# A change to a kernel

A Trainium2 kernel in raw Bass. Each change is traced through the code before it is run; then its result is given, and at the end why.

## The inputs

From the reference program:

~~~python
kernel_name = 'mk_conv_seq_d4_conv_nchw512_r2_d4b286'
~~~

The reference program's inputs, by name, type and shape:

~~~text
x: float32 [1, 256, 32, 32]
L0_conv_w_qkv: float32 [384, 256]
L0_conv_w_proj: float32 [256, 128]
L0_conv_b_proj: float32 [256]
L0_conv_pos_bias: float32 [1, 8, 16, 16]
L0_conv_gamma: float32 [256]
L0_conv_beta: float32 [256]
L1_conv_gn_gamma: float32 [256]
L1_conv_gn_beta: float32 [256]
L1_conv_wq: float32 [256, 256]
L1_conv_bq: float32 [256]
L1_conv_wk: float32 [256, 256]
L1_conv_bk: float32 [256]
L1_conv_wv: float32 [256, 256]
L1_conv_bv: float32 [256]
L1_conv_wo: float32 [256, 256]
L1_conv_bo: float32 [256]
L2_conv_gamma: float32 [256]
L2_conv_beta: float32 [256]
L2_conv_w_qkv: float32 [768, 256]
L2_conv_b_qkv: float32 [768]
L2_conv_w_proj: float32 [256, 256]
L2_conv_b_proj: float32 [256]
L3_conv_Wq: float32 [128, 256]
L3_conv_bq: float32 [128]
L3_conv_Wk: float32 [128, 256]
L3_conv_bk: float32 [128]
L3_conv_Wv: float32 [256, 256]
L3_conv_bv: float32 [256]
L3_conv_Ws: float32 [32, 256]
L3_conv_bs: float32 [32]
L3_conv_We: float32 [32, 256]
L3_conv_be: float32 [32]
~~~

## The kernel

This version passes the check below. Parts that the changes do not touch are left out, as marked.

~~~python
from contextlib import ExitStack
import concourse.bass as bass
from concourse import mybir
F32 = mybir.dt.float32
F32R = mybir.dt.float32r
ALU = mybir.AluOpType
ACT = mybir.ActivationFunctionType
AX = mybir.AxisListType
P = 128
C = 256
KC = C // P
N = 1024
HALF = 512
NH = 8
TILES = N // P
DP = 32
LEAD = (16, 12, 12)
LAG = 2
STEPS = NH * TILES
E_BUFS = 4
LAYERS = 3
HEAD_DIM = (16, 32, 32)
POS_ROWS = 4
SPLIT_ROWS = tuple(3 * d + (POS_ROWS if d == 16 else 0) for d in HEAD_DIM)
SHIFT_ROW = P - 2
RING = 3
REC_PARTS = 8
NORM_GROUP = 8
EPS_LN = 1e-5
EPS_GN = (None, 1e5, 1e-5)
# ... lines 31 to 34 left out
RES = 16
W_COLS = (3 * 128 + C, 4 * C, 4 * C)
def attention_chain(nc, x, w0, w1, w2, w3, pos_bias, cols, row3, out):
    ctx = ExitStack()
    with ctx:
        def sb(name, shape, dt=F32):
            return ctx.enter_context(nc.sbuf_tensor(name, shape, dt))
        def sem(name):
            return ctx.enter_context(nc.semaphore(name))
        X = sb("X", [P, KC, N])
        XN = sb("XN", [P, KC, N])
# ... lines 46 to 52 left out
        V = sb("V", [P, TILES, NH * DP])
        E = sb("E", [P, E_BUFS, N])
# ... lines 55 to 59 left out
        W = [sb(f"W{l}", [P, KC, W_COLS[l]]) for l in range(LAYERS)]
# ... lines 61 to 93 left out
        XT = E[:, :, :].rearrange("p a n -> p (a n)")[:, 0:TILES * (C + 1)].rearrange("p (t c) -> p t c", t=TILES)
        QK = V
        QK_prod = pv_sb[:, :, :].rearrange("p a (t d) -> p (a t) d", d=P)
        QS = att[:, 0, 0:TILES * L3_DIM].rearrange("p (t d) -> p t d", t=TILES)
# ... lines 98 to 103 left out
        S = ctx.enter_context(nc.psum_tensor("S", [P, 2 * RING, HALF], F32))
        B = S[:, 0:RING, :]
        A = S[:, RING:2 * RING, :]
        PV = ctx.enter_context(nc.psum_tensor("PV", [P, HALF], F32))
        M = ctx.enter_context(nc.psum_tensor("M", [P, HALF], F32))
        B_PROJ, GAM, BET = [(0, 1), (12, 13), (24, 25)], [(2, 3), (14, 15), (26, 27)], [(4, 5), (16, 17), (28, 29)]
        BQ, BK, BV = [None, (6, 7), (18, 19)], [None, (8, 9), (20, 21)], [None, (10, 11), (22, 23)]
        BE = 30
# ... lines 112 to 143 left out
        UNITS = [[("q", 0, 0), ("q", 0, 1), ("k", 0, 0), ("k", 0, 1), ("v", 0, 4), ("v", 4, 4)]]
# ... lines 145 to 149 left out
        def qk_index(l, n):
            return QK0[l] + sum(x[0] != "v" for x in UNITS[l][:n])
        LATE = [{}] + 2 * [{2: 8, 4: 9, 6: 10, 8: 11}]
        STACK_DMAS = 6
        def stack_count(l):
            return 16 * STACK_DMAS * (l + 1)
        REC_LAYER = 3 * REC_PARTS + 3
        def rec_count(l, h):
            return l * REC_LAYER + (REC_PARTS * (h // 2 + 1) if h < 6 else 3 * REC_PARTS + (1 if h == 6 else 3))
        def score_unit(i):
            return i // (2 * TILES), i // 2 % TILES, i % 2
        PAIRS = STEPS // 2
        SUMS = PAIRS - 1
        def sum_count(l, j):
            return (l - 1) * SUMS + j + 1
        def den_count(l, h, part):
            return 2 * ((l - 1) * NH + h) + part + 1
        ROWS_STEP = (2, 4, 4)
        p0 = SPLIT_ROWS[0] - POS_ROWS
        QKS_BANK, XT_BANK = (0, 2), (4, 5)
        KE_BANK = (1, 3)
        FINAL = (0, 2, 4, 5)
        UNIT_ORDER = (0, 2, 1, 3)
        QUARTER = HALF // 2
        block = ctx.enter_context(nc.Block())
        def head_source(l, h):
            return (0, 16 * h) if l == 0 else (h // 4, DP * (h % 4))
        def load_stack(eng, l, h, operands="qk"):
            c, p = head_source(l, h)
            rows = HEAD_DIM[l]
            for name in operands:
                stack, parts = (q_stack, (qH, qH, qL)) if name == "q" else (k_stack, (kH, kL, kH))
                for blk, src in enumerate(parts):
                    eng.dma_start(stack[rows * blk:rows * (blk + 1), h, :].bitcast(F32),
                                  src[p:p + rows, c, :].bitcast(F32)).then_inc(stack_dma[h], 16)
        @block.sync
        def _(sp):
# ... lines 187 to 201 left out
            def shift_rows(l, h):
                n = l * NH + h
                sp.wait_ge(rows_used, 2 * (n + 1))
                for r, src in ((0, mH), (1, mL)):
                    row = SHIFT_ROW + r
                    sp.dma_start(q_stack[row:row + 1, h, :].bitcast(F32)
                                 .rearrange("o (t c) -> o t c", t=TILES),
                                 src[:, n % 2, :].bitcast(F32)).then_inc(shift_dma[n % 2], 16)
            for l in range(LAYERS):
                if l:
                    sp.wait_ge(b_done, 2 * STEPS * l)
                for part, name in enumerate("qk"):
                    sp.wait_ge(split_ready, QK0[l] + 2 * (part + 1))
# ... lines 215 to 228 left out
        def _(pool):
# ... lines 230 to 279 left out
            for l in range(LAYERS):
# ... lines 281 to 296 left out
                for j in range(PAIRS):
                    if j < SUMS:
                        g, h, q = l * STEPS + 2 * j, j // 4, j % 4
                        pool.wait_ge(e_ready, 2 * (g + 2))
                        if done:
# ... lines 302 to 305 left out
                    if j >= 15 and j % 8 in (7, 0):
                        pool.wait_ge(sum_ready, sum_count(l, min(j, SUMS - 1)))
                        normalise(l, j // 4 - 3)
                        done += 1
# ... lines 310 to 312 left out
        def _(act):
# ... lines 314 to 318 left out
            def link(ins):
                chain[0] += 1
                ins.then_inc(act_chain, 1)
                act.wait_ge(act_chain, chain[0])
# ... lines 323 to 351 left out
            def probabilities(l, i):
                h, t, half = score_unit(i)
                g, v = l * STEPS + i // 2, 2 * l * STEPS + i
                if g >= E_BUFS and half == 0:
                    act.wait_ge(pv_done, g + 1 - E_BUFS)
                    if l:
                        act.wait_ge(sum_ready, sum_count(l, i // 4 - 2) if i >= 8 else (l - 1) * SUMS)
                act.wait_ge(b_done, v + 1)
                act.activation(E[:, g % E_BUFS, HALF * half:HALF * (half + 1)], B[:, v % RING, :],
                               ACT.Exp).then_inc(e_ready, 1)
            def sums_out(h):
                act.wait_ge(pv_done, TILES * (h + 1))
                if h:
                    act.wait_ge(gathered, h)
                act.activation(sums_sb[:, :], PV[:, :], ACT.Copy).then_inc(sums_ready, 1)
            def pv_out(h):
                r, slot = 64 * (h % 2), h // 2 % 2
                act.wait_ge(gathered, h + 1)
                if h >= 4:
                    act.wait_ge(rec_ready, rec_count(0, h - 4))
                    act.wait_ge(att_ready, 2 * (h - 3))
                if h < NH - 1:
                    act.activation(den_sb[r:r + 64, slot, :], M[64:128, :], ACT.Copy).then_inc(pv_used, 1)
                act.activation(pv_sb[r:r + 64, slot, :], M[0:64, :], ACT.Copy).then_inc(pv_used, 1 if h < NH - 1 else 2)
            def odd_numerators(l, h):
                n = l * NH + h
                act.wait_ge(pv_done, TILES * (n + 1))
                act.wait_ge(pv_used, 2 * n)
                act.activation(odd_num, PV[64:128, :], ACT.Copy).then_inc(odd_ready, 1)
            def odd_denominators(l, h):
                act.wait_ge(den_done, den_count(l, h, 1))
                act.activation(odd_den[:, :], M[64:128, :], ACT.Copy).then_inc(odd_ready, 1)
            for l in range(LAYERS):
# ... lines 385 to 402 left out
                for n in range(len(UNITS[l])):
                    if l == 0 and n == 4:
                        act.wait_ge(v_ones, 1)
                    project_out(l, n)
                for s in range(0, STEPS, 2):
                    h = s // TILES - 1
                    if s % TILES == 0 and s and l == 0:
# ... lines 410 to 436 left out
            def key_out(half):
                cs = slice(HALF * half, HALF * (half + 1))
                act.wait_ge(ke_done, half + 1)
                act.activation(Ke[:, cs], S[L3_DIM:2 * L3_DIM, KE_BANK[half], :], ACT.Identity,
                               bias=col[L3_DIM:2 * L3_DIM, BE:BE + 1]).then_inc(ke_used, 1)
                act.activation(ke_stack[:, cs], S[0:L3_STACK, KE_BANK[half], :], ACT.Identity,
                               bias=col[0:L3_STACK, BE:BE + 1]).then_inc(ke_used, 1)
            key_out(0)
            key_out(1)
            act.wait_ge(max_ready, 1)
            for c in range(KC):
                act.activation(energy[:, c, :], M[:, P + L3_DIM * c:P + L3_DIM * (c + 1)], ACT.Exp,
                               bias=esum[:, 0, c:c + 1], accum_out=esum[:, 1, c:c + 1]).then_inc(en_exp, 1)
            for u in (1, 3):
                act.wait_ge(vo_done, u + 1)
                act.activation(XN[:, u // 2, HALF:N], S[:, FINAL[u], :], ACT.Copy).then_inc(fin_act, 1)
        @block.vector
        def _(dve):
            chain = [0]
            def link(ins):
                chain[0] += 1
                ins.then_inc(dve_chain, 1)
                dve.wait_ge(dve_chain, chain[0])
            dve.memset(q_stack[:, 0:NH // 2, :].bitcast(F32), 0.0).then_inc(stacks_clear, 1)
            dve.wait_ge(pos_dma, 16)
            pv_rows = pos_v[:, :, :].rearrange("p (y two) x -> p y two x", two=2)
            tmp_rows = pos_t[:, :, :].rearrange("p (y two) x -> p y two x", two=2)
            link(dve.tensor_scalar(pos_t[:, 0:RES, :], pos_in[:, :, :], 0.25, None, ALU.mult))
            link(dve.tensor_scalar(pos_t[:, RES:2 * RES, :], pos_in[:, :, :], 0.75, None, ALU.mult))
            quarter, most = pos_t[:, 0:RES, :], pos_t[:, RES:2 * RES, :]
            link(dve.tensor_tensor(pv_rows[:, 1:RES, 0, :], most[:, 1:RES, :], quarter[:, 0:RES - 1, :], ALU.add))
            link(dve.tensor_tensor(pv_rows[:, 0:RES - 1, 1, :], most[:, 0:RES - 1, :], quarter[:, 1:RES, :], ALU.add))
            link(dve.tensor_copy(pv_rows[:, 0, 0, :], pos_in[:, 0, :]))
            link(dve.tensor_copy(pv_rows[:, RES - 1, 1, :], pos_in[:, RES - 1, :]))
            pos_x = pos.rearrange("p (y x two) -> p y x two", y=2 * RES, two=2)
            link(dve.tensor_scalar(pos_t[:, :, :], pos_v[:, :, :], 0.25, None, ALU.mult))
            link(dve.scalar_tensor_tensor(out=pos_x[:, :, 1:RES, 0], in0=pos_v[:, :, 1:RES], scalar=0.75,
                                          in1=pos_t[:, :, 0:RES - 1], op0=ALU.mult, op1=ALU.add))
            link(dve.scalar_tensor_tensor(out=pos_x[:, :, 0:RES - 1, 1], in0=pos_v[:, :, 0:RES - 1], scalar=0.75,
                                          in1=pos_t[:, :, 1:RES], op0=ALU.mult, op1=ALU.add))
            link(dve.tensor_copy(pos_x[:, :, 0, 0], pos_v[:, :, 0]))
            link(dve.tensor_copy(pos_x[:, :, RES - 1, 1], pos_v[:, :, RES - 1]))
            dve.tensor_copy(posH[:, :], pos).then_inc(pos_ready, 1)
            dve.wait_ge(pos_ready, 1)
            dve.tensor_tensor(posL[:, :], pos, posH[:, :].bitcast(F32), ALU.subtract).then_inc(pos_ready, 1)
            dve.wait_ge(cols_in, 16)
            def split(l, n):
                kind, c, half = UNITS[l][n]
                i = qk_index(l, n)
                cols_ = slice(HALF * half, HALF * (half + 1))
                dve.wait_ge(proj_used, UNIT0[l] + n + 1)
                if n not in LATE[l].values():
                    dve.tensor_copy((qH if kind == "q" else kH)[:, c, cols_], q_full[:, i % 4, :]).then_inc(high_ready, 1)
                    dve.wait_ge(high_ready, 4 * l + n + 1)
                dve.tensor_tensor((qL if kind == "q" else kL)[:, c, cols_], q_full[:, i % 4, :],
                                  (qH if kind == "q" else kH)[:, c, cols_].bitcast(F32),
                                  ALU.subtract).then_inc(split_ready, 1)
            def maxima(l, i):
                h, t, half = score_unit(i)
                n, u = l * NH + h, 2 * l * STEPS + i
                dve.wait_ge(a_done, u + 1)
                if t == 0 and half == 0 and n >= 2:
                    dve.wait_ge(negmax_ready, n - 1)
                dve.tensor_reduce(max16[:, n % 2, half * TILES + t:half * TILES + t + 1],
                                  A[:, u % RING, :], AX.X, ALU.max, negate=True).then_inc(a_used, 1)
                if t == TILES - 1 and half == 1:
                    dve.wait_ge(a_used, u + 1)
                    if n >= 2:
                        dve.wait_ge(rows_done, n - 1)
                    dve.tensor_tensor(negmax[:, n % 2, :], max16[:, n % 2, 0:TILES],
                                      max16[:, n % 2, TILES:2 * TILES], ALU.min).then_inc(negmax_ready, 1)
            def max_rows(l, h):
                n = l * NH + h
                dve.wait_ge(rows_done, n + 1)
                if n >= 2:
                    dve.wait_ge(shift_dma[n % 2], 32 * (n // 2))
                dve.tensor_copy(mH[:, n % 2, :], M[0:TILES, 0:P]).then_inc(rows_used, 1)
                dve.wait_ge(rows_used, 2 * n + 1)
                dve.tensor_tensor(mL[:, n % 2, :], M[0:TILES, 0:P], mH[:, n % 2, :].bitcast(F32),
                                  ALU.subtract).then_inc(rows_used, 1)
            def even_numerators(l, h):
                n, r, slot = l * NH + h, 64 * (h % 2), h // 2 % 2
                dve.wait_ge(odd_ready, den_count(l, h, 0))
                dve.wait_ge(att_ready, 2 * (n - 3))
                if h == 3:
                    dve.wait_ge(att_tail, 2 * l)
                dve.tensor_tensor(pv_sb[r:r + 64, slot, :], PV[0:64, :], odd_num, ALU.add).then_inc(pv_used, 1)
            def even_denominators(l, h):
                n, r, slot = l * NH + h, 64 * (h % 2), h // 2 % 2
                dve.wait_ge(odd_ready, den_count(l, h, 1))
                dve.wait_ge(rec_ready, rec_count(l, h - 4) if h >= 4 else rec_count(l - 1, h + NH - 4))
                dve.tensor_tensor(den_sb[r:r + 64, slot, :], M[0:64, :], odd_den[:, :], ALU.add).then_inc(pv_used, 1)
            def reciprocals(l, pair, part):
                n = l * NH + 2 * pair
                if part == 0:
                    dve.wait_ge(pv_used, 2 * (n + 2))
                    dve.wait_ge(att_ready, 2 * n)
                    if l and pair == 0:
                        dve.wait_ge(att_tail, 2 * l)
                cs = slice(HALF // REC_PARTS * part, HALF // REC_PARTS * (part + 1))
                dve.reciprocal(rec_sb[:, cs], den_sb[:, pair % 2, cs]).then_inc(rec_ready, 1)
            def last_heads(l):
                n = l * NH + NH - 2
                dve.wait_ge(pv_used, 2 * (n + 1))
                dve.wait_ge(att_ready, 2 * (n - 1))
                dve.reciprocal(rec_sb[0:64, :], den_sb[0:64, 1, :]).then_inc(rec_ready, 1)
                if l:
                    even_numerators(l, NH - 1)
                    even_denominators(l, NH - 1)
                    dve.wait_ge(pv_used, 2 * (n + 2))
                else:
                    dve.wait_ge(gathered, NH)
                dve.wait_ge(att_ready, 2 * n)
                for part in range(2):
                    cs = slice(QUARTER * part, QUARTER * (part + 1))
                    dve.reciprocal(rec_sb[64:128, cs], den_sb[64:128, 1, cs] if l else M[64:128, cs]).then_inc(rec_ready, 1)
                dve.wait_ge(pv_used, 2 * (n + 2))
                dve.wait_ge(rec_ready, REC_LAYER * (l + 1))
                for half in range(2):
                    src = slice(64 + DP * half, 64 + DP * half + DP)
                    dve.tensor_tensor(att[P - DP:P, KC - 1, HALF * half + QUARTER:HALF * (half + 1)],
                                      pv_sb[src, 1, QUARTER:HALF], rec_sb[src, QUARTER:HALF],
                                      ALU.mult).then_inc(att_tail, 1)
            def group_norm(l):
                g = gsmall
                dve.tensor_scalar(qbias[:, :], col[:, BQ[l][0]:BQ[l][1] + 1], float(HEAD_DIM[l]) ** -0.5, None,
                                  ALU.mult).then_inc(qbias_set, 1)
                dve.wait_ge(qbias_set, l)
                dve.wait_ge(stats_in, 4 * l)
                for c in range(KC):
                    dve.bn_aggr(mv[:, c, :], stats[:, c, :, :].rearrange("p a b -> p (a b)")).then_inc(stat_ready, 1)
                dve.wait_ge(stat_ready, 3 * l - 1)
                dve.wait_ge(stat_done, 2 * l - 1)
                link(dve.tensor_tensor(g[:, 1, :], mv[:, :, 0], M[:, 2:4], ALU.subtract))
                link(dve.tensor_tensor(g[:, 2, :], g[:, 1, :], g[:, 1, :], ALU.mult))
                dve.tensor_tensor(g[:, 3, :], g[:, 2, :], mv[:, :, 1], ALU.add).then_inc(stat_ready, 1)
                dve.wait_ge(sd_ready, l + 1)
                link(dve.reciprocal(g[:, 5, :], g[:, 4, :]))
                link(dve.tensor_tensor(g[:, 5, :], g[:, 5, :], col[:, GAM[l][0]:GAM[l][1] + 1], ALU.mult))
                link(dve.tensor_tensor(g[:, 6, :], g[:, 5, :], M[:, 2:4], ALU.mult))
                link(dve.tensor_tensor(g[:, 6, :], col[:, BET[l][0]:BET[l][1] + 1], g[:, 6, :], ALU.subtract))
                for u in UNIT_ORDER:
                    c, cs = u // 2, slice(HALF * (u % 2), HALF * (u % 2 + 1))
                    dve.tensor_scalar(XN[:, c, cs], X[:, c, cs], g[:, 5, c:c + 1], g[:, 6, c:c + 1],
                                      ALU.mult, ALU.add).then_inc(xn_ready, 1)
            def unit_stats(u):
                dve.bn_stats(stats[:, u // 2, u % 2, :],
                             X[:, u // 2, HALF * (u % 2):HALF * (u % 2 + 1)]).then_inc(stats_in, 1)
            for l in range(LAYERS):
                if l:
                    group_norm(l)
                n_units = len(UNITS[l])
                late = set(LATE[l].values())
                for n in range(n_units):
                    if UNITS[l][n][0] != "v" and n not in late:
                        split(l, n)
                for a in range(0, LEAD[l], 2):
                    for i in range(2 * a, 2 * a + 4):
                        maxima(l, i)
                    if a + 2 == TILES:
                        max_rows(l, 0)
                for s in range(0, STEPS, 2):
                    if l == 0 and s % TILES == ROWS_STEP[l] and s // TILES + 1 < NH:
                        max_rows(l, s // TILES + 1)
                    for i in range(2 * (s + LEAD[l]), min(2 * (s + LEAD[l]) + 4, 2 * STEPS)):
                        maxima(l, i)
                    if l and s and s % TILES == 0:
                        even_numerators(l, s // TILES - 1)
                    if l and s > TILES and s % TILES == 2:
                        even_denominators(l, s // TILES - 1)
                    if l and s % TILES == ROWS_STEP[l] and s // TILES + 1 < NH:
                        max_rows(l, s // TILES + 1)
                    for s1 in (s, s + 1):
                        after = s1 - LAG - (5 if l == 0 else 3)
                        pair, part = after // (2 * TILES) - 1, after % (2 * TILES)
                        if 0 <= pair and part < REC_PARTS:
                            reciprocals(l, pair, part)
                last_heads(l)
                if l == 0:
                    link(dve.tensor_copy(obias[:, :], col[:, B_PROJ[0][0]:B_PROJ[0][1] + 1]))
                else:
                    dve.wait_ge(vb_done, l)
                    link(dve.tensor_tensor(obias[:, :], M[:, 0:2], col[:, B_PROJ[l][0]:B_PROJ[l][1] + 1], ALU.add))
                for i, u in enumerate(UNIT_ORDER):
                    c, half = u // 2, u % 2
                    cs = slice(HALF * half, HALF * (half + 1))
                    dve.wait_ge(out_done, 4 * l + i + 1)
                    dve.scalar_tensor_tensor(out=X[:, c, cs], in0=S[:, u, :], scalar=obias[:, c:c + 1],
                                             in1=X[:, c, cs], op0=ALU.add, op1=ALU.add).then_inc(x_ready, 1)
                    if l == 1 and i:
                        dve.wait_ge(x_ready, 4 * l + i)
                        unit_stats(UNIT_ORDER[i - 1])
                dve.wait_ge(x_ready, 4 * (l + 1))
                if l == 1:
                    unit_stats(UNIT_ORDER[3])
                if l == 0:
                    for i, u in enumerate(UNIT_ORDER):
                        c, half = u // 2, u % 2
                        cs = slice(HALF * half, HALF * (half + 1))
                        dve.wait_ge(ln_done, half + 1)
                        dve.tensor_tensor(att[:, c, cs], X[:, c, cs], S[:, 4 + half, :], ALU.subtract).then_inc(ln_in, 1)
                    dve.wait_ge(sd_ready, 1)
                    dve.reciprocal(rstd8[:, 1, :], rstd8[:, 0, :]).then_inc(rstd_ready, 1)
                    dve.wait_ge(ln_in, 4)
                    for i, u in enumerate(UNIT_ORDER):
                        c, half = u // 2, u % 2
                        cs = slice(HALF * half, HALF * (half + 1))
                        dve.wait_ge(ln_done, 4 + half)
                        dve.tensor_tensor(X[:, c, cs], att[:, c, cs], B[:, half, :], ALU.mult).then_inc(ln_scaled, 1)
                        if i >= 2:
                            dve.wait_ge(ln_out, i - 1)
                            unit_stats(UNIT_ORDER[i - 2])
                    for i in (2, 3):
                        dve.wait_ge(ln_out, i + 1)
                        unit_stats(UNIT_ORDER[i])
            dve.wait_ge(row_in, 16)
            dve.tensor_reduce(fold[:, :], ident[:, :].rearrange("p (g d) -> p d g", d=L3_DIM), AX.X, ALU.add).then_inc(fold_set, 1)
            for t in range(TILES):
                b = t % 2
                dve.wait_ge(t_done, t + 1)
                dve.tensor_tensor(QK[:, t, :], S[:, QKS_BANK[b], 0:2 * P], bias3[:, 0:2 * P], ALU.add).then_inc(dve_chain, 1)
                chain[0] += 1
                dve.tensor_tensor(QS[:, t, :], S[:, QKS_BANK[b], 2 * P:L3_QKS], bias3[:, 2 * P:L3_QKS],
                                  ALU.add).then_inc(t_used, 1)
                dve.wait_ge(dve_chain, chain[0])
                link(dve.tensor_tensor(QK_prod[:, t, :], QK[:, t, 0:P], QK[:, t, P:2 * P], ALU.mult))
                dve.tensor_reduce(gate[:, 0, t:t + 1], QK_prod[:, t, :], AX.X, ALU.add).then_inc(gate_sums, 1)
            dve.wait_ge(gate_exp, 1)
            link(dve.tensor_scalar(gate[:, 2, :], gate[:, 1, :], 1.0, None, ALU.add))
            link(dve.reciprocal(gate[:, 3, :], gate[:, 2, :]))
            dve.wait_ge(t_used, TILES)
            dve.tensor_tensor(QS, QS, gate[:, 3, :].rearrange("p (t o) -> p t o", o=1).to_broadcast([P, TILES, L3_DIM]),
                              ALU.mult).then_inc(qs_ready, 1)
            dve.wait_ge(parts_done, 1)
            dve.tensor_copy(G_parts, PV[:, 0:C + 1]).then_inc(parts_used, 1)
            def key_low(half):
                cs = slice(HALF * half, HALF * (half + 1))
                mid = slice(L3_DIM, 2 * L3_DIM)
                dve.wait_ge(ke_used, 2 * (half + 1))
                dve.tensor_tensor(ke_stack[mid, cs], Ke[:, cs], ke_stack[mid, cs].bitcast(F32),
                                  ALU.subtract).then_inc(ke_ready, 1)
            dve.wait_ge(G_done, 1)
            dve.tensor_copy(G_sb[:, 0:2 * L3_DIM], M[:, 0:2 * L3_DIM]).then_inc(G_used, 1)
            dve.tensor_copy(G_sb[0:1, 2 * L3_DIM:], M[0:1, 2 * L3_DIM:3 * L3_DIM]).then_inc(G_used, 1)
            dve.wait_ge(en_done, 1)
            dve.tensor_reduce(esum[:, 0, :], M[:, P:P + KC * L3_DIM].rearrange("p (c d) -> p c d", c=KC), AX.X, ALU.max,
                              negate=True).then_inc(max_ready, 1)
            key_low(0)
            dve.wait_ge(en_exp, 2)
            link(dve.reciprocal(esum[:, 2, :], esum[:, 1, :]))
            for c in range(KC):
                dve.tensor_scalar(soft[:, c, :, :], energy[:, c:c + 1, :].to_broadcast([P, 3, L3_DIM]), esum[:, 2, c:c + 1],
                                  None, ALU.mult).then_inc(soft_ready, 1)
            key_low(1)
            dve.wait_ge(at_done, 1)
            dve.tensor_copy(at_stack, M[0:L3_STACK, C:2 * C]).then_inc(at_ready, 1)
            dve.wait_ge(at_ready, 1)
            low = slice(2 * L3_DIM, L3_STACK)
            dve.tensor_tensor(at_stack[low, :], M[low, C:2 * C], at_stack[low, :].bitcast(F32),
                              ALU.subtract).then_inc(at_ready, 1)
            for u in (0, 2):
                dve.wait_ge(vo_done, u + 1)
                dve.tensor_copy(XN[:, u // 2, 0:HALF], S[:, FINAL[u], :]).then_inc(fin_dve, 1)
        @block.tensor
        def _(pe):
            def keep_warm(n):
                for _ in range(n):
                    pe.matmul(PV[:, 0:P], ones[:, :], ones[:, :], start=True, stop=True)
            def projection(l, n, chunks=range(KC)):
                kind, c, half = UNITS[l][n]
                u = UNIT0[l] + n
                src = X if l == 0 else XN
                if n >= RING and (0 in chunks or kind == "v"):
                    pe.wait_ge(proj_used, u - RING + 1)
                if kind == "v":
                    t, tiles = c, half
                    wide = HALF // tiles
                    for j in range(tiles):
                        for kc in range(KC):
                            mm = pe.matmul(B[:, u % RING, wide * j:wide * (j + 1)],
                                           src[:, kc, P * (t + j):P * (t + j + 1)],
                                           W[l][:, kc, 2 * wide:3 * wide], start=(kc == 0), stop=(kc == KC - 1))
                else:
                    wide = P if l == 0 else C
                    off = (0 if kind == "q" else wide) + P * c
                    for kc in chunks:
                        mm = pe.matmul(B[:, u % RING, :], W[l][:, kc, off:off + P],
                                       src[:, kc, HALF * half:HALF * (half + 1)],
                                       start=(kc == 0), stop=(kc == KC - 1))
                if KC - 1 in chunks:
                    mm.then_inc(proj_done, 1)
            def scores_for_max(l, i):
                h, t, half = score_unit(i)
                u = 2 * l * STEPS + i
                if t == 0 and half == 0:
                    pe.wait_ge(stack_dma[h], stack_count(l))
                if u >= RING:
                    pe.wait_ge(a_used, u - RING + 1)
                pe.matmul(A[:, u % RING, :], q_stack[0:SHIFT_ROW, h, P * t:P * (t + 1)],
                          k_stack[0:SHIFT_ROW, h, HALF * half:HALF * (half + 1)],
                          start=True, stop=True).then_inc(a_done, 1)
            def transpose_max(l, h):
                n = l * NH + h
                pe.wait_ge(negmax_ready, n + 1)
                if n:
                    pe.wait_ge(rows_used, 2 * n)
                if l == 0 and h >= 3:
                    pe.wait_ge(pv_used, 2 * (h - 2))
                if l and h:
                    pe.wait_ge(pv_used, 2 * (n - 1))
                pe.transpose(M[0:TILES, 0:P], negmax[:, n % 2, :], ident[:, :]).then_inc(rows_done, 1)
            def scores(l, i):
                h, t, half = score_unit(i)
                v = 2 * l * STEPS + i
                if t == 0 and half == 0:
                    n = l * NH + h
                    pe.wait_ge(shift_dma[n % 2], 32 * (n // 2 + 1))
                if v >= RING:
                    pe.wait_ge(e_ready, v - RING + 1)
                pe.matmul(B[:, v % RING, :], k_stack[:, h, P * t:P * (t + 1)],
                          q_stack[:, h, HALF * half:HALF * (half + 1)],
                          start=True, stop=True).then_inc(b_done, 1)
            def values(l, s):
                g, h, t = l * STEPS + s, s // TILES, s % TILES
                n = l * NH + h
                if t == 0 and h + l:
                    if l == 0:
                        pe.wait_ge(sums_ready, h)
                    else:
                        pe.wait_ge(pv_used, 2 * n - 1)
                pe.wait_ge(e_ready, 2 * (g + 2))
                for r in range(4):
                    tile, half = r // 2, r % 2
                    mm = pe.matmul(PV[DP * r:DP * (r + 1), :], V[:, t + tile, DP * h:DP * (h + 1)],
                                   E[:, (g + tile) % E_BUFS, HALF * half:HALF * (half + 1)],
                                   start=(t == 0), stop=(t == TILES - 2))
                mm.then_inc(pv_done, 2)
            def denominators(l, h, part):
                n = l * NH + h
                last = h == NH - 1 and part == 1
                if part == 0:
                    pe.wait_ge(rows_used, 2 * min(n + 2, (l + 1) * NH))
                    pe.wait_ge(pv_used, 2 * n)
                pe.wait_ge(sum_ready, sum_count(l, 4 * h + 2 * part + (0 if last else 1)))
                groups = [(E_sum[2 * part + r // 2][:, HALF * (r % 2):HALF * (r % 2 + 1)], r) for r in range(2 if last else 4)]
                if last:
                    g = (l + 1) * STEPS - 2
                    groups += [(E[:, (g + r // 2) % E_BUFS, HALF * (r % 2):HALF * (r % 2 + 1)], r) for r in range(4)]
                for k, (rhs, r) in enumerate(groups):
                    mm = pe.matmul(M[DP * r:DP * (r + 1), :], ones[:, 0:DP], rhs, start=(part == 0),
                                   stop=(part == 1 and k >= len(groups) - 4))
                mm.then_inc(den_done, 1)
            def gather_sums(h):
                pe.wait_ge(sums_ready, h + 1)
                pe.wait_ge(rows_used, 2 * min(h + 3, NH))
                if h:
                    pe.wait_ge(pv_used, 2 * h)
                pe.matmul(M[:, :], gather[:, :], sums_sb[:, :], start=True, stop=True).then_inc(gathered, 1)
            pe.wait_ge(ones_set, 1)
            keep_warm(18)
            for l in range(LAYERS):
                pe.wait_ge(w_in[l], 16)
                if l == 0:
                    pe.wait_ge(x_in[0], 16)
                else:
                    keep_warm(14)
                    pe.wait_ge(stat_ready, 3 * l - 1)
                    pe.matmul(M[:, 2:4], group_avg[:, :], mv[:, :, 0], start=True, stop=True).then_inc(stat_done, 1)
                    keep_warm(3)
                    pe.wait_ge(stat_ready, 3 * l)
                    pe.matmul(M[:, 4:6], group_avg[:, :], gsmall[:, 3, :], start=True, stop=True).then_inc(stat_done, 1)
                    keep_warm(6)
                    pe.wait_ge(xn_ready, 4 * (l - 1) + 2)
                late = set(LATE[l].values())
                for n in range(len(UNITS[l])):
                    if n == 1:
                        if l:
                            pe.wait_ge(xn_ready, 4 * l)
                        else:
                            pe.wait_ge(x_in[1], 16)
                    if n == 4 and l == 0:
                        pe.wait_ge(w_v, 16)
                    if n not in late:
                        projection(l, n)
                if l == 0:
                    keep_warm(12)
                    pe.wait_ge(const_set, 7)
                    pe.wait_ge(one_rows_in, 48)
                    pe.wait_ge(pos_rows, 16 * 4)
                for a in range(0, LEAD[l], 2):
                    for i in range(2 * a, 2 * a + 4):
                        scores_for_max(l, i)
                        tile = i // 2
                        if i % 2 and tile + 1 in LATE[l] and UNITS[l][LATE[l][tile + 1]][0] != "v":
                            projection(l, LATE[l][tile + 1], (0,))
                        if i % 2 and tile in LATE[l]:
                            projection(l, LATE[l][tile], (1,))
                    if a + 2 == TILES:
                        transpose_max(l, 0)
                pe.wait_ge(proj_used, UNIT0[l] + len(UNITS[l]))
                for s in range(0, STEPS, 2):
                    if s % TILES == ROWS_STEP[l] and s // TILES + 1 < NH:
                        transpose_max(l, s // TILES + 1)
                    for i in range(2 * s, 2 * s + 4):
                        if i + 2 * LEAD[l] < 2 * STEPS:
                            scores_for_max(l, i + 2 * LEAD[l])
                        scores(l, i)
                        if i % 4 == 1 and s >= LAG:
                            values(l, s - LAG)
                            if s % TILES == 2 and s > TILES:
                                if l == 0:
                                    gather_sums(s // TILES - 1)
                                else:
                                    denominators(l, s // TILES - 1, 1)
                            if s % TILES == 6 and l:
                                denominators(l, s // TILES, 0)
                values(l, STEPS - LAG)
                if l == 0:
                    gather_sums(NH - 1)
                else:
                    denominators(l, NH - 1, 1)
                wo = (W_COLS[l] - C)
                if l:
                    pe.wait_ge(pv_used, 2 * (l + 1) * NH)
                    for c in range(KC):
                        for kc in range(KC):
                            mm = pe.matmul(M[:, c:c + 1], W[l][:, kc, wo + P * c:wo + P * (c + 1)],
                                           col[:, BV[l][kc]:BV[l][kc] + 1], start=(kc == 0), stop=(kc == KC - 1))
                    mm.then_inc(vb_done, 1)
                pe.wait_ge(e_ready, 2 * STEPS * (l + 1))
                pe.wait_ge(a_used, 2 * STEPS * (l + 1))
                for kc in range(KC):
                    pe.wait_ge(att_ready, 2 * (l * NH + 4 * (kc + 1)))
                    if kc == KC - 1:
                        pe.wait_ge(att_tail, 2 * (l + 1))
                    for u in UNIT_ORDER:
                        c, half = u // 2, u % 2
                        mm = pe.matmul(S[:, u, :], W[l][:, kc, wo + P * c:wo + P * (c + 1)],
                                       att[:, kc, HALF * half:HALF * (half + 1)], start=(kc == 0), stop=(kc == KC - 1))
                        if kc == KC - 1:
                            mm.then_inc(out_done, 1)
                if l == 0:
                    for half in range(2):
                        pe.wait_ge(x_ready, 2 * (half + 1))
                        for kc in range(KC):
                            mm = pe.matmul(S[:, 4 + half, :], chan_avg[:, :], X[:, kc, HALF * half:HALF * (half + 1)],
                                           start=(kc == 0), stop=(kc == KC - 1))
                        mm.then_inc(ln_done, 1)
                    for t in range(TILES):
                        if t % 4 == 0:
                            pe.wait_ge(sq_ready, 2 + 2 * (t // 4))
                        for kc in range(KC):
                            mm = pe.matmul(M[:, 8 + t:9 + t], XN[:, kc, P * t:P * (t + 1)], chan_avg[:, 0:1],
                                           start=(kc == 0), stop=(kc == KC - 1))
                    mm.then_inc(ln_done, 1)
                    pe.wait_ge(rstd_ready, 1)
                    for t in range(TILES):
                        mm = pe.matmul(B[:, t // 4, P * (t % 4):P * (t % 4 + 1)],
                                       rstd8[:, 1, t:t + 1].to_broadcast([P, P]), ident[:, :], start=True, stop=True)
                        if t % 4 == 3:
                            mm.then_inc(ln_done, 1)
            def keys(half, kc):
                mm = pe.matmul(S[0:L3_STACK, KE_BANK[half], :], W3[:, kc, L3_COLS:L3_COLS + L3_STACK],
                               X[:, kc, HALF * half:HALF * (half + 1)], start=(kc == 0), stop=(kc == KC - 1))
                if kc == KC - 1:
                    mm.then_inc(ke_done, 1)
            def residual(u):
                pe.matmul(S[:, FINAL[u], :], ident[:, :], X[:, u // 2, HALF * (u % 2):HALF * (u % 2 + 1)],
                          start=True, stop=False)
            pe.wait_ge(w_in[3], 16)
            for t in range(TILES):
                b = t % 2
                if t % 4 == 0:
                    pe.wait_ge(x_ready, 4 * LAYERS - (2 if t == 0 else 0))
                if t >= 2:
                    pe.wait_ge(t_used, t - 1)
                for kc in range(KC):
                    mm = pe.matmul(S[:, QKS_BANK[b], 0:L3_QKS], X[:, kc, P * t:P * (t + 1)], W3[:, kc, 0:L3_QKS],
                                   start=(kc == 0), stop=(kc == KC - 1))
                mm.then_inc(t_done, 1)
                if t >= 2:
                    pe.wait_ge(xt_used, t)
                for kc in range(KC):
                    mm = pe.transpose(S[:, XT_BANK[b], P * kc:P * (kc + 1)], X[:, kc, P * t:P * (t + 1)], ident[:, :])
                mm.then_inc(xt_done, 1)
            for kc in range(KC):
                keys(0, kc)
            pe.wait_ge(qs_ready, 1)
            pe.wait_ge(xt_used, TILES + 1)
            for t in range(TILES):
                r = L3_DIM * (t % 4)
                mm = pe.matmul(PV[r:r + L3_DIM, 0:C + 1], QS[:, t, :], XT[:, t, :], start=(t < 4), stop=(t >= 4))
            mm.then_inc(parts_done, 1)
            keys(1, 0)
            pe.wait_ge(parts_used, 1)
            pe.wait_ge(fold_set, 1)
            for kc in range(KC):
                pe.matmul(M[:, L3_DIM * kc:L3_DIM * (kc + 1)], G_parts[:, P * kc:P * (kc + 1)], fold[:, :],
                          start=True, stop=True)
            pe.matmul(M[0:1, 2 * L3_DIM:3 * L3_DIM], G_parts[:, C:C + 1], fold[:, :],
                      start=True, stop=True).then_inc(G_done, 1)
            keys(1, 1)
            pe.wait_ge(G_used, 2)
            for c in range(KC):
                out_cols = M[:, P + L3_DIM * c:P + L3_DIM * (c + 1)]
                for kc in range(KC):
                    pe.matmul(out_cols, W3[:, kc, L3_QKS + P * c:L3_QKS + P * (c + 1)],
                              G_sb[:, L3_DIM * kc:L3_DIM * (kc + 1)], start=(kc == 0), stop=False)
                mm = pe.matmul(out_cols, bias3[0:1, L3_QKS + P * c:L3_QKS + P * (c + 1)], G_sb[0:1, 2 * L3_DIM:],
                               start=False, stop=True)
            mm.then_inc(en_done, 1)
            pe.wait_ge(t_used, TILES)
            for u in range(2):
                residual(u)
            pe.wait_ge(soft_ready, KC)
            for c in range(KC):
                mm = pe.transpose(M[0:L3_STACK, C + P * c:C + P * (c + 1)], soft[:, c, :, :].rearrange("p r d -> p (r d)"), ident[:, :])
            mm.then_inc(at_done, 1)
            for u in range(2, 4):
                residual(u)
            pe.wait_ge(at_ready, 2)
            pe.wait_ge(ke_ready, 2)
            for u in range(4):
                c, half = u // 2, u % 2
                pe.matmul(S[:, FINAL[u], :], at_stack[:, P * c:P * (c + 1)], ke_stack[:, HALF * half:HALF * (half + 1)],
                          start=False, stop=True).then_inc(vo_done, 1)
def kernel(**inputs):
    import numpy as np
    from concourse import bacc
    from concourse.bass_utils import run_bass_kernel_spmd
    g = {k: np.ascontiguousarray(v) for k, v in inputs.items()}
    def chunks(w):
        return np.ascontiguousarray(w.reshape(KC, P, -1).transpose(1, 0, 2))
    wp0 = np.zeros((NH, DP, C), np.float32)
    wp0[:, 0:16] = g["L0_conv_w_proj"].T.reshape(NH, 16, C)
    w0 = chunks(np.concatenate([g["L0_conv_w_qkv"].T, wp0.reshape(NH * DP, C)], 1))
    w1 = chunks(np.concatenate([g[f"L1_conv_w{n}"].T for n in "qkvo"], 1))
    w2 = chunks(np.concatenate([g["L2_conv_w_qkv"].T, g["L2_conv_w_proj"].T], 1))
    w3 = chunks(np.concatenate([g[f"L3_conv_W{n}"].T for n in "qksveee"], 1))
    vectors = [g["L0_conv_b_proj"], g["L0_conv_gamma"], g["L0_conv_beta"],
               g["L1_conv_bq"], g["L1_conv_bk"], g["L1_conv_bv"],
               g["L1_conv_bo"], g["L1_conv_gn_gamma"], g["L1_conv_gn_beta"],
               g["L2_conv_b_qkv"][0:C], g["L2_conv_b_qkv"][C:2 * C], g["L2_conv_b_qkv"][2 * C:],
               g["L2_conv_b_proj"], g["L2_conv_gamma"], g["L2_conv_beta"]]
    cols = np.zeros((P, 40), np.float32)
    for i, v in enumerate(vectors):
        cols[:, 2 * i:2 * i + 2] = v.reshape(KC, P).T
    cols[0:L3_STACK, 30] = np.tile(g["L3_conv_be"], 3)
    row3 = np.concatenate([g[f"L3_conv_b{n}"] for n in "qksv"])[None, :]
    arrays = {"x_in_dram": g["x"].reshape(KC, P, N), "w0_dram": w0, "w1_dram": w1, "w2_dram": w2, "w3_dram": w3,
              "pos_dram": g["L0_conv_pos_bias"], "cols_dram": cols, "row3_dram": row3}
    nc = bacc.Bacc("TRN2", target_bir_lowering=False, num_devices=1)
    args = [nc.dram_tensor(n, a.shape, mybir.dt.from_np(a.dtype), kind="ExternalInput").ap() for n, a in arrays.items()]
    out = nc.dram_tensor("out_dram", (KC, P, N), F32, kind="ExternalOutput").ap()
    attention_chain(nc, *args, out)
    r = run_bass_kernel_spmd(nc, [arrays], core_ids=[0])
    return r.results[0]["out_dram"].reshape(1, C, 32, 32)
~~~

## The check

Each version is built for the chip and then run in the instruction-level simulator with its race detector on. The run must end, and the outputs must be finite and agree with the reference within bounds. A version can fail by a data race, a semaphore race, a deadlock, NaN or inf, wrong values, a read of memory that it has not written, or a refusal by the build. The simulator fills memory that was never written with NaN and refuses most reads of bytes that still belong to an earlier tile. The race detector takes semaphore waits and drains, with what follows from them, as order. Queue order serves between TensorE's matmuls and transposes, except in the row-tile case below; on another engine it does not order a compute instruction's write after an earlier compute instruction's read, whatever the distance. It also counts as data races, when nothing orders them, two engines on one PSUM bank and 32-partition quadrant, reads included; two matmuls from different row tiles of one tiling mode into one bank and quadrant; and two Pool instructions in which different Q7 cores both read or both write the same 16 partitions, the cores being counted from each operand's start partition. A wait on an engine's compute instruction covers its earlier compute instructions. Most reads of SBUF or PSUM bytes last written under another tensor's name are refused, padding included.

## Change 1, to the kernel above

~~~diff
--- before.py
+++ after.py
@@ -600,12 +600,12 @@
                         max_rows(l, s // TILES + 1)
                     for i in range(2 * (s + LEAD[l]), min(2 * (s + LEAD[l]) + 4, 2 * STEPS)):
                         maxima(l, i)
+                        if l and i % 4 == 1 and s % TILES == ROWS_STEP[l] and s // TILES + 1 < NH:
+                            max_rows(l, s // TILES + 1)
                     if l and s and s % TILES == 0:
                         even_numerators(l, s // TILES - 1)
                     if l and s > TILES and s % TILES == 2:
                         even_denominators(l, s // TILES - 1)
-                    if l and s % TILES == ROWS_STEP[l] and s // TILES + 1 < NH:
-                        max_rows(l, s // TILES + 1)
                     for s1 in (s, s + 1):
                         after = s1 - LAG - (5 if l == 0 else 3)
                         pair, part = after // (2 * TILES) - 1, after % (2 * TILES)
@@ -835,7 +835,8 @@
                         transpose_max(l, 0)
                 pe.wait_ge(proj_used, UNIT0[l] + len(UNITS[l]))
                 for s in range(0, STEPS, 2):
-                    if s % TILES == ROWS_STEP[l] and s // TILES + 1 < NH:
+                    rows_now = s % TILES == ROWS_STEP[l] and s // TILES + 1 < NH
+                    if rows_now and l == 0:
                         transpose_max(l, s // TILES + 1)
                     for i in range(2 * s, 2 * s + 4):
                         if i + 2 * LEAD[l] < 2 * STEPS:
@@ -843,6 +844,8 @@
                         scores(l, i)
                         if i % 4 == 1 and s >= LAG:
                             values(l, s - LAG)
+                            if rows_now and l:
+                                transpose_max(l, s // TILES + 1)
                             if s % TILES == 2 and s > TILES:
                                 if l == 0:
                                     gather_sums(s // TILES - 1)
~~~

### Trace

1. Hunks in order.
   - DVE, added: for l ≥ 1, `max_rows(l, s // TILES + 1)` moves inside the `for i in range(2 * (s + LEAD[l]), min(..., 2 * STEPS))` loop, gated by `i % 4 == 1`. It touches M[0:8, 0:128], mH, mL, rows_done, rows_used and shift_dma.
   - DVE, removed: the same call after `even_denominators`.
   - PE: the `transpose_max` before the i loop is kept for l == 0 only, with the name rows_now.
   - PE, added: for l ≥ 1, `transpose_max` follows `values(l, s - LAG)` at i % 4 == 1. It touches M, negmax, rows_done, and the negmax_ready, rows_used and pv_used waits.

2. Layer 0. Is it altered? DVE still uses the `if l == 0 and s % TILES == ROWS_STEP[l]` line and PE uses `rows_now and l == 0`. Eight heads each give rows_used 2 increments, so rows_used is 16 after layer 0. Nothing changed there.

3. First trip, l = 1, s = 4, head 1 (n = 9).
   - PE: the i loop is 8..11. At i = 8 it issues scores_for_max(32) and scores(8); at i = 9 it issues scores_for_max(33), scores(9), values(1, 2), then transpose_max(1, 1). That waits negmax_ready 10, rows_used 18 and pv_used 16.
   - DVE: i runs over range(32, 36). Of PE, maxima 32 and 33 need only a_done for units that PE issued before the transpose. 33 % 4 == 1 calls max_rows(1, 1), which waits rows_done 10.
   - negmax_ready 10 comes from unit 31, taken at s = 2 (i 28..31). Is there a cycle? No: DVE gets to max_rows after units PE has already issued, and PE's needs come from earlier DVE work and, for pv_used 16, from ACT in layer 0. maxima 34 and 35 follow on both sides.

4. Does M clash at the new PE place? `denominators` part 1 is issued at s % 8 == 2 and part 0 at s % 8 == 6; `values` writes PV only. The transpose at s % 8 == 4 still falls between them, and `pe.wait_ge(pv_used, 2 * (n - 1))` covers the readers of the previous head's sums. Part 0 waits `rows_used, 2 * min(n + 2, (l + 1) * NH)`, so it starts after max_rows has read M. Order on M is kept.

5. Middle trip, l = 1, s = 12, head 2 (n = 10). PE: transpose needs pv_used 18. Head 0's numerators are DVE at s = 8 and its denominators DVE at s = 10, both ahead of DVE's s = 12. DVE: i is range(48, 52), and i = 49 calls max_rows(1, 2). No wait is circular.

6. Do all trips meet an i with i % 4 == 1? The condition `s // TILES + 1 < NH` admits s = 4, 12, 20, 28, 36, 44, 52. LEAD[1] = 12, STEPS = 64, 2 * STEPS = 128.
   - s = 44: range(112, 116), i = 113 calls max_rows(1, 6). Good.
   - s = 52: range(2 * 64, min(132, 128)) = range(128, 128), which is empty. The call for head 7 sits inside the loop body, so it is never issued. The removed lines stood outside the loop and did issue it.

7. PE at s = 52: its loop is i = 104..107, not shortened by LEAD, since only `scores_for_max` is guarded by `i + 2 * LEAD[l] < 2 * STEPS`. At i = 105 transpose_max(1, 7) is issued. negmax_ready 16 was reached when DVE took unit 127 at s = 50; rows_used 30 comes from head 6; pv_used 2 * 14 = 28 covers head 5, finished at DVE s = 50. So rows_done goes to 16 with nobody to read the row.

8. Who waits for head 7's rows_used? Printed increments of rows_used are only in max_rows, two per call. After layer 0: 16; layer 1 heads 0..6: 14; total 30.
   - PE at s = 54 (s % 8 == 6, l = 1): denominators(1, 6, 0) has n = 14 and waits rows_used 2 * min(16, 16) = 32. It holds at 30.
   - SP: shift_rows(1, 7) waits rows_used 2 * 16 = 32 as well. Without it, scores(1, 112) could not pass its shift_dma[1] wait of 32 * 8 = 256.

9. Can DVE still get to a later max_rows and supply the missing counts? The next call is max_rows(2, 0) in layer 2. Before it, DVE at s = 56 runs even_numerators(1, 6), waiting odd_ready 13. ACT gives that after pv_done 8 * 15 = 120, and the last values for head 6 is values(1, 54), issued by PE at s = 56, behind the blocked s = 54 wait. PE waits on DVE's rows_used, DVE waits on odd_ready, ACT on pv_done, and pv_done on PE. The wait never ends.

10. Parts of SP, Pool and ACT are left out, but rows_used is the count from a DVE reader, and the printed PE wait alone closes the cycle. Steps 3 to 5 found no earlier race. The missing head 7 call occurs on every schedule, so the forecast is a stop in layer 1 around s = 54, before any output of wrong value is stored.

Verdict before the run: it deadlocks (chance of passing: 2 in 100).

### Result

The version deadlocked.

~~~text
DeadlockException: Deadlock detected!
simulate(): machine quiescent with 7 timeline(s) still parked — deadlock:
  Core 0: PE waits for DVE, DVE waits for ACT, ACT waits for PE.
  Core 0: PE is stuck at I-5212 (EventSemaphore, just before kernel.py:786): rows_used (Sem140) is 30 and must be >= 32. DVE I-3063 (TensorCopy, kernel.py:513) would add 1, but comes 75 instructions after I-2938, where DVE is stuck; 13 more instructions would add to it.
  Core 0: DVE is stuck at I-2938 (EventSemaphore, just before kernel.py:523): odd_ready (Sem151) is 12 and must be >= 13. ACT I-1515 (Activation, kernel.py:380) would add 1, but comes 6 instructions after I-1504, where ACT is stuck; 19 more instructions would add to it.
  Core 0: ACT is stuck at I-1504 (Activation, kernel.py:360): b_done (Sem143) is 238 and must be >= 239. PE I-5218 (Matmult, kernel.py:756) would add 1, but comes 5 instructions after I-5212, where PE is stuck; 145 more instructions would add to it.
  Core 0: SP is stuck at I-215 (DMACopy, kernel.py:207): rows_used (Sem140) is 30 and must be >= 32. DVE I-3063 (TensorCopy, kernel.py:513) would add 1, but comes 75 instructions after I-2938, where DVE is stuck; 13 more instructions would add to it.
  Core 0: PL is stuck at I-501 (EventSemaphore, just before kernel.py:305): e_ready (Sem144) is 238 and must be >= 240. ACT I-1504 (Activation, kernel.py:360) would add 1, but ACT is stuck at it; 145 more instructions would add to it.
~~~

## Trying a fix

Step 6 found it: `max_rows(l, 7)` is lost where the unit range is empty. Hence PE and SP stand at rows_used 30 of 32 and DVE at odd_ready 12 of 13. The call must be issued outside the empty loop, in layer 2 as well.

~~~diff
--- before.py
+++ after.py
@@ -603,4 +603,6 @@
                         if l and i % 4 == 1 and s % TILES == ROWS_STEP[l] and s // TILES + 1 < NH:
                             max_rows(l, s // TILES + 1)
+                    if l and s + LEAD[l] >= STEPS and s % TILES == ROWS_STEP[l] and s // TILES + 1 < NH:
+                        max_rows(l, s // TILES + 1)
                     if l and s and s % TILES == 0:
                         even_numerators(l, s // TILES - 1)
~~~

In layers 1 and 2 the new condition holds only at s = 52, where the loop is empty, so each head gets one call and rows_used gains 16 per layer. PE issues the transpose for head 7 after `values(l, 50)`, which needs no later DVE work. The remaining risk is a race or a left-out wait after the old stopping point, hidden until now; the waits around M look unchanged in effect. Chance of passing: 92 in 100.

The patched version passed the check.

The run bears out the cause and the forecast: with `max_rows` for head 7 issued, all three layers end clean. The patched version was not run on a chip. The patch cures the fault and adds no wait beyond those inside the restored call. It gives up nothing of the change, since no `maxima` remain at `s = 52`. The same call could also stand after `even_denominators`, its old place, because neither even call is issued at `s % TILES == 4`.

## Why change 1 failed

The deciding rule comes from the code: a wait needs its increments, and a call placed in a loop body is issued only when the range holds a matching i. Before the change the call stood outside the clipped loop, so head 7 got its two increments of `rows_used`. The Trainium skill's page "Debugging Trainium Hangs" names unsatisfiable semaphore waits as a usual cause of hangs, so a chip would hang too (not run).

The trace in hindsight. The forecast was right. Step 6 decided it, and step 8 counted the totals that the message prints.

One link in step 9 is false: "ACT on pv_done". ACT stops earlier, at `b_done` 238 with 239 needed, before its `pv_done` 120 wait for head 6. The value 239 belongs to unit 128 + 110, whose scores PE issues just after the blocked `denominators`. The cycle PE, DVE, ACT stands.

The passing run of the patched version bears out steps 3 to 5: the moved calls bring neither a race nor a circular wait in the other trips. Step 10 notes the left-out SP, Pool and ACT parts, but the printed PE wait carries the verdict.

To carry over. When a call is moved inside a loop whose range is clipped at the end, evaluate the range for the last trip that needs the call, and compare the semaphore total with what the other engines still wait for.
